# A change to a kernel

A Trainium2 kernel in raw Bass. Each change is traced through the code before it is run; then its result is given, and at the end why.

## The inputs

From the reference program:

~~~python
kernel_name = 'mk_sandwich_d1_jaxref_r4_669de5'
~~~

The reference program's inputs, by name, type and shape:

~~~text
L0_attn_x: float32 [1, 4096, 256]
L0_attn_w_qkv: float32 [256, 768]
L0_attn_b_qkv: float32 [768]
L0_attn_w_proj: float32 [256, 256]
L0_attn_b_proj: float32 [256]
L0_ffn_q_proj_w: float32 [128, 256]
L0_ffn_router_w: float32 [48, 128]
L0_ffn_aux_keys: float32 [1024, 128]
L0_ffn_aux_values: float32 [1024, 256]
L0_ffn_reliability_mask: float32 [1024]
L0_ffn_unc_w1: float32 [64, 256]
L0_ffn_unc_b1: float32 [64]
L0_ffn_unc_w2: float32 [1, 64]
L0_ffn_unc_b2: float32 [1]
L0_ffn_gate_w1: float32 []
L0_ffn_gate_bias: float32 []
~~~

## The kernel

This version passes the check below. Parts that the changes do not touch are left out, as marked.

~~~python
from contextlib import ExitStack
import concourse.bass as bass
from concourse import mybir
F32 = mybir.dt.float32
BF16 = mybir.dt.bfloat16
F32R = mybir.dt.float32r
ALU = mybir.AluOpType
ACT = mybir.ActivationFunctionType
AX = mybir.AxisListType
P = 128
CH = 512
EPS = 1e-5
# ... lines 13 to 18 left out
def sandwich_kernel(nc, x, w_qkv, b_qkv, w_proj, b_proj, q_proj_w, router_w, aux_keys, aux_values,
                    reliability_mask, unc_w1, unc_b1, unc_w2, unc_b2, gate_w1, gate_bias, out):
    _, T, C = x.shape
    H = 16
    D = C // H
    NT = T // P
    NC = T // CH
    TPC = CH // P
# ... lines 27 to 38 left out
    KG = NT
    AHEAD = 2
    PAIRS = NC // 2
    ITS = H * PAIRS
    LEAD = 8
# ... lines 44 to 46 left out
    SRING = 3
    S_BANK = [4, 5, 6]
# ... lines 49 to 63 left out
    RUS = 64
# ... lines 65 to 67 left out
    out_t = out[0].rearrange("(t p) c -> p t c", p=P)
    parts_dram = nc.dram_tensor("qk_parts", (2, 2, C, T), F32, kind="Internal").ap()
    with ExitStack() as ctx:
        def sb(name, shape, dt=F32):
            return ctx.enter_context(nc.sbuf_tensor(name, shape, dt))
        def sem(name):
            return ctx.enter_context(nc.semaphore(name))
        ps = ctx.enter_context(nc.psum_tensor("ps", [P, 8, CH], F32))
        x_sb = sb("x_sb", [P, NT, C])
# ... lines 77 to 86 left out
        v_head = sb("v_head", [P, NB, NT, 32])
# ... lines 88 to 93 left out
        mv = sb("mv", [P, TPC, 2])
        rstd = sb("rstd", [P, TPC])
        veps = sb("veps", [P, TPC])
        minus_half = sb("minus_half", [P, TPC])
# ... lines 98 to 114 left out
        ru = work[:, 6144:6656]
        g1T = k_raw[:, 2048:2560]
        o2 = [work[:, 1024 * b:1024 * (b + 1)].rearrange("p (t c) -> p t c", t=TPC) for b in range(4)]
        res = [v.rearrange("p (t c) -> p t c", t=TPC) for v in (k_raw[:, 2560:3584], v_head_flat[:, 0:1024])]
        picked_flat = [q_raw[:, 1024 * (b + 2):1024 * (b + 3)] for b in range(2)]
# ... lines 120 to 126 stand in the diff
        bproj = k_raw[:, 7680:8192].rearrange("p (a c) -> p a c", a=2)
        keys = q_raw[:, 4096:5120].rearrange("p (v c) -> p v c", v=NV)
# ... lines 129 to 134 left out
        ones = q_raw[:, 7232:7360]
        small = q_raw[:, 7360:7424]
        rbias, u2w, u2b, gw, gb = (small[:, i:i + 1] for i in range(5))
        lvs, lvm, lvr = (small[:, i:i + 1] for i in range(5, 8))
        nbias, wsum, wrec = (small[:, i:i + TPC] for i in range(8, 8 + 3 * TPC, TPC))
        lv, learned, gate, gtmp = (q_raw[:, i:i + NT] for i in range(7424, 7424 + 4 * NT, NT))
        top8 = q_raw[:, 7552:7584].rearrange("p (i e) -> p i e", i=TPC)
        o_mv = q_raw[:, 7584:7616].rearrange("p (b t s) -> p b t s", b=4, s=2)
        o_rstd, o_nmean, o_shift = (q_raw[:, i:i + 16].rearrange("p (b t) -> p b t", b=4) for i in range(7616, 7664, 16))
        hvar = q_raw[:, 7664:7664 + NT]
# ... lines 145 to 150 stand in the diff
        wqkv_in = sem("wqkv_in")
        w_in = sem("w_in")
# ... lines 153 to 185 left out
        comb_used = sem("comb_used")
# ... lines 187 to 194 left out
        w3_e = sem("w3_e")
        pow_own = sem("pow_own")
        aT_psum = sem("aT_psum")
        aT_ready = sem("aT_ready")
        y_psum = sem("y_psum")
        y_own = sem("y_own")
        y_evac = sem("y_evac")
# ... lines 202 to 205 left out
        hT_ready = sem("hT_ready")
        r_psum = sem("r_psum")
        r_ready = sem("r_ready")
        u_ready = sem("u_ready")
        l_psum = sem("l_psum")
        l_ready = sem("l_ready")
# ... lines 212 to 214 left out
        e_ready = sem("e_ready")
# ... lines 216 to 218 left out
        wT_ready = sem("wT_ready")
        agg_psum = sem("agg_psum")
        agg_ready = sem("agg_ready")
        lv_ready = sem("lv_ready")
        lv_own = sem("lv_own")
        lvt_ready = sem("lvt_ready")
        lvt_used = sem("lvt_used")
        hv_own = sem("hv_own")
        hv_done = sem("hv_done")
        g_own = sem("g_own")
        g_e = sem("g_e")
        g_a = sem("g_a")
        o_own = sem("o_own")
        o_var = sem("o_var")
        o_rs = sem("o_rs")
# ... lines 234 to 239 stand in the diff
        block = ctx.enter_context(nc.Block())
        @block.sync
        def _(sp):
            for c in range(NC):
                sp.dma_start(x_sb[:, TPC * c:TPC * (c + 1), :], x_t[:, TPC * c:TPC * (c + 1), :]).then_inc(x_in[min(c, 2)], 16)
            with sp.Fori(0, NC) as c:
                for g in range(4):
                    sp.wait_ge(split_done, c * 4 + (g + 1 + CREDIT[split_done]))
                    dst = parts_dram[g // 2, :, (g % 2) * P:(g % 2 + 1) * P, bass.ds(c * CH, CH)]
                    sp.dma_start(dst.rearrange("r f t -> f r t"), qk_part[:, g, :, :]).then_inc(parts_out[g], 16)
# ... lines 250 to 254 left out
            def load_stack(h, b, after):
                for n, (row, pq, pk) in enumerate(zip(SLOT_ROW, SLOT_Q, SLOT_K)):
                    for m, (stack, qk, part) in enumerate(((k_stack, 1, pk), (q_stack, 0, pq))):
                        sp.wait_ge(pv_done, after + (2 * n + m) * LOAD_EVERY)
                        sp.dma_start(stack[row:row + D, b, 0:T].bitcast(F32), parts_dram[qk, part, h * D:(h + 1) * D, :]
                                     ).then_inc(stack_in[b], 16)
            for g in (0, 2, 1, 3):
                sp.wait_ge(parts_out[g], 16 * (NC + 1))
# ... lines 263 to 268 left out
            sp.wait_ge(pv_done, (ITS - PAIRS) * KG + CREDIT[pv_done])
            sp.wait_ge(w3_init, 5)
            for dst, src in (
# ... lines 272 to 278 left out
                (rbias[RUS:RUS + F1, :], unc_b1.rearrange("(f a) -> f a", a=1)),
                (u2w[RUS:RUS + F1, :], unc_w2.rearrange("a f -> f a")),
                (u2b, unc_b2.partition_broadcast(P)),
                (gw, gate_w1.partition_broadcast(P)),
                (gb, gate_bias.partition_broadcast(P)),
                (rkT[MASKROW:MASKROW + 1, :], reliability_mask.rearrange("(a n) -> a n", a=1)),
# ... lines 285 to 295 stand in the diff
            pool.dma_start(bqk, b_qkv[0:2 * C].rearrange("(g p) -> p g", p=P), allow_slow_non_contiguous=True).then_inc(w_in, 16)
            for a in range(2):
                pool.dma_start(bv[:, a, :], b_qkv[2 * C:3 * C].partition_broadcast(P)).then_inc(w_in, 16)
            pool.memset(minus_half[:], -0.5).then_inc(consts, 1)
# ... lines 300 to 306 left out
            for s, n in CREDIT.items():
# ... lines 308 to 312 left out
            def powers(n, own, rs):
                pool.sem_inc(pool_passed, 1)
                pool.tensor_scalar(veps[:, 0:TPC], mv[:, 0:TPC, 1], EPS, None, ALU.add).then_inc(own, 1)
                pool.wait_ge(own, n)
                pool.tensor_tensor(rstd[:, 0:TPC], veps[:, 0:TPC], minus_half[:, 0:TPC], ALU.pow).then_inc(rs, 1)
# ... lines 318 to 341 left out
            with pool.Fori(0, NC) as c:
                for j in range(2):
                    pool.wait_ge(v_evac, c * 2 + (j + 1 + CREDIT[v_evac]))
                    pair = v_rows[:, bass.ds(c * TPC + 2 * j, 2), :]
# ... lines 346 to 375 left out
            pool.wait_ge(pv_done, (ITS - PAIRS) * KG + CREDIT[pv_done])
            pool.memset(rkT, 0.0).then_inc(w3_init, 1)
            pool.memset(ones, 1.0).then_inc(w3_init, 1)
# ... lines 379 to 383 left out
            with pool.Fori(H * NC - NC + AHEAD, H * NC) as c:
# ... lines 385 to 389 left out
            def normed_variance(c):
                pool.wait_ge(rs_ready, c * 2 + 2)
                pool.tensor_tensor(veps[:, :], rstd[:, :], rstd[:, :], ALU.mult).then_inc(hv_own, 1)
                pool.wait_ge(hv_own, c + 1)
                pool.tensor_tensor(hvar[:, TPC * c:TPC * (c + 1)], veps[:, :], mv[:, :, 1], ALU.mult).then_inc(hv_done, 1)
# ... lines 395 to 420 stand in the diff
            act.activation(lead[:, :], ident[:, 0:1], ACT.Copy)
            def move_xnT(c):
                act.wait_ge(t_ready, c + 1)
                act.activation(xnT[:, bass.ds(c, 1), :, :].rearrange("p a k t -> p (a k) t"), ps[:, 0:2, :],
# ... lines 425 to 442 left out
            def copy_xnT(c, b):
                act.wait_ge(v_ready, c * 2 + (CREDIT[v_ready] - 2))
# ... lines 445 to 459 left out
            def move_max_row(b, c, n, m):
                act.wait_ge(mrow_ready, n + 1 + CREDIT[mrow_ready])
                bank = S_BANK[(row_at[m] if n is not m else m - 2) % SRING]
                act.activation(q_stack[MROW:MROW + MROWS, b, bass.ds(c * CH, CH)], ps[0:MROWS, bank, :],
                               ACT.Copy).then_inc(mrow_done, 1)
            def exponential(g, a, it):
# ... lines 466 to 468 left out
                bank = S_BANK[score_at[2 * g + a] % SRING]
                act.activation(probs[:, g % DEPTH, a, :], ps[:, bank, :], ACT.Exp, scale=SCALE).then_inc(exp_done, 1)
            def move_aT(c):
                act.wait_ge(aT_psum, c + 1)
                act.activation(aT[:, :, :], ps[:, 0:2, :], ACT.Copy).then_inc(aT_ready, 1)
            def move_hT(c):
                act.wait_ge(hT_psum, c + 1)
                act.activation(hT, ps[:, 0:2, :], ACT.Copy).then_inc(hT_ready, 1)
            def move_ru(c):
                act.wait_ge(r_psum, c + 1)
                act.activation(ru, ps[:, 3, :], ACT.Identity, bias=rbias).then_inc(r_ready, 1)
            def move_o(it):
                act.wait_ge(pv_done, it * KG + (KG + CREDIT[pv_done]))
                act.wait_ge(comb_ready, it + 1)
                act.activation(o_sb[:, :], ps[:, O_BANK, 0:QH], ACT.Copy).then_inc(o_evac, 1)
            def attend(it, next_row, moves={}):
# ... lines 485 to 501 left out
                for a in range(2):
                    exponential(g, a, 0)
# ... lines 504 to 511 stand in the diff
                act.wait_ge(r_ready, c + 1)
                act.activation(g1T[RUS:RUS + F1, :], ru[RUS:RUS + F1, :], ACT.Gelu).then_inc(u_ready, 1)
            def exponentials(n):
# ... lines 515 to 521 stand in the diff
                if n >= 2:
                    act.wait_ge(agg_psum, n - 1)
                act.activation(wT2[n % 2], ps[:, 0:2, :], ACT.Copy).then_inc(wT_ready, 1)
# ... lines 525 to 598 stand in the diff
                return x_sb[:, bass.ds(c * TPC + i, 1), :].rearrange("p a c -> p (a c)")
            def x_stats(c):
                tile_stats(lambda i: x_tile(c, i), c, st_own).then_inc(st_done, 1)
            def norm_chunk(c):
                dve.wait_ge(rstd_done, c + 1)
                for i in range(TPC):
                    dve.tensor_scalar(xn[:, i, :], x_tile(c, i), mv[:, i, 0:1], rstd[:, i:i + 1],
                                      ALU.subtract, ALU.mult).then_inc(xn_ready, 1)
            def split(c, g):
                dve.wait_ge(f_ready, c * 8 + (2 * (g + 1) + CREDIT[f_ready]))
# ... lines 609 to 626 left out
            with dve.Fori(0, NC - 2) as c:
# ... lines 628 to 631 left out
            def combine_used(it, bank, pair, h):
                o = ps[:, bank, 0:2 * P].rearrange("p (i e) -> p i e", i=2)[:, :, 0:4 * (D + 1)].rearrange(
                    "p i (a d) -> p i a d", a=4)
# ... lines 635 to 641 stand in the diff
                for p in pieces:
                    k, mi = p % 16, first + p // 16
                    slot = (p + turn + (it is not None and p > COMB_AFTER)) % 2
                    if k == 0:
                        dve.wait_ge(negmax_ready, mi + CREDIT[negmax_ready])
# ... lines 647 to 649 left out
                    if p == COMB_AFTER and it is not None:
                        combine_used(it, 2 * turn, pair, h)
                    if k == 15:
                        dve.wait_ge(max_used, mi * 16 + (16 + CREDIT[max_used]))
                        dve.wait_ge(nmparts_ready, mi + CREDIT[nmparts_ready])
                        dve.tensor_reduce(negmax[:, :], partial[:, :, :], AX.X, ALU.max,
                                          negate=True).then_inc(negmax_ready, 1)
            def h_tile(c, i):
                return v_rows[:, c * TPC + i, :]
# ... lines 659 to 665 stand in the diff
                                  bproj, ALU.add).then_inc(y_evac, 1)
            def projected_stats(c):
                dve.wait_ge(y_evac, 2 * c + 2)
                if c > 0:
                    dve.wait_ge(hv_done, c)
                tile_stats(lambda i: h_tile(c, i), c * 4, y_own).then_inc(var_ready, 1)
            def add_block(c):
                dve.wait_ge(rs_ready, 2 * c + 1)
                for i in range(TPC):
                    last = dve.tensor_scalar(h_tile(c, i), h_tile(c, i), mv[:, i, 0:1], rstd[:, i:i + 1],
                                             ALU.subtract, ALU.mult)
                last.then_inc(y_own, 1)
                dve.wait_ge(y_own, c * 4 + 2)
                xc = x_sb[:, TPC * c:TPC * (c + 1), :]
                dve.tensor_tensor(xc, xc, v_rows[:, TPC * c:TPC * (c + 1), :], ALU.add).then_inc(y_own, 1)
            def block_stats(c):
                dve.wait_ge(y_own, c * 4 + 3)
                tile_stats(lambda i: block_x(c, i), c * 4 + 3, y_own).then_inc(var_ready, 1)
            def norm_block(c):
                dve.wait_ge(rs_ready, 2 * c + 2)
                for i in range(TPC):
                    last = dve.tensor_scalar(h_tile(c, i), block_x(c, i), mv[:, i, 0:1], rstd[:, i:i + 1],
                                             ALU.subtract, ALU.mult)
# ... lines 689 to 695 stand in the diff
                dve.wait_ge(top_ready, n + 1)
                dve.tensor_scalar(nbias[:, i:i + 1], top8[:, i, 0:1], -RSQ, None, ALU.mult)
                dve.match_replace(picked[n % 2], top8[:, i, :], sc, TAKEN).then_inc(picked_ready, 1)
            def weigh(n):
                i = n % TPC
                dve.wait_ge(e_ready, n + 1)
                dve.wait_ge(picked_ready, n + 1)
                dve.scalar_tensor_tensor(out=wts_flat[n % 2], in0=picked_flat[n % 2], scalar=TAKEN, in1=wts_flat[n % 2],
                                         op0=ALU.is_equal, op1=ALU.mult,
                                         accum_out=wsum[:, i:i + 1]).then_inc(w_sum, 1)
                dve.wait_ge(w_sum, n + 1)
                dve.reciprocal(wrec[:, i:i + 1], wsum[:, i:i + 1]).then_inc(wr_ready, 1)
            def keep_agg(n):
                dve.wait_ge(agg_psum, n + 1)
                dve.wait_ge(wr_ready, n + 1)
                dve.tensor_scalar(attn_rows[:, n, :], ps[:, 2, 0:C], wrec[:, n % TPC:n % TPC + 1], None,
                                  ALU.mult).then_inc(agg_ready, 1)
            def keep_learned(c):
                dve.wait_ge(l_psum, c + 1)
                dve.tensor_scalar(learned[:, TPC * c:TPC * (c + 1)], ps[:, 2 if c == 0 else 3, 0:TPC], u2b, None,
                                  ALU.add).then_inc(l_ready, 1)
            def mean_log():
                dve.wait_ge(lvt_ready, 1)
                dve.tensor_scalar(lvm, ps[:, 3, 0:1], 1.0 / T, 1e-6, ALU.mult, ALU.add).then_inc(lvt_used, 1)
                dve.wait_ge(lvt_used, 1)
# ... lines 721 to 727 stand in the diff
                dve.reciprocal(gate[:, lo:hi], gtmp[:, lo:hi]).then_inc(g_own, 1)
                dve.wait_ge(g_own, own + 2)
                dve.scalar_tensor_tensor(out=lv[:, lo:hi], in0=gate[:, lo:hi], scalar=2.5, in1=lv[:, lo:hi],
                                         op0=ALU.mult, op1=ALU.add).then_inc(g_own, 1)
                dve.wait_ge(g_own, own + 3)
# ... lines 733 to 767 stand in the diff
            dve.tensor_copy(wcat[:, :, RUS:RUS + F1], ps[:, 2, P:P + CC * F1].rearrange("p (k n) -> p k n", k=CC)
                            ).then_inc(w3_e, 1)
            dve.wait_ge(w3_t, 2)
            dve.tensor_copy(rkT[0:RD, :].rearrange("p (a n) -> p a n", a=2), ps[0:RD, 0:2, :]).then_inc(w3_e, 1)
            dve.tensor_copy(wcat[:, :, 0:RD], ps[:, 2, 2 * P:3 * P].rearrange("p (k n) -> p k n", k=CC)[:, :, 0:RD]
                            ).then_inc(w3_e, 1)
            combine_used(ITS - 1, 3, PAIRS - 2, H - 1)
            projected(0, 0)
            projected(0, 1)
            projected_stats(0)
# ... lines 778 to 873 stand in the diff
                for i in range(TPC):
                    for k in range(CC):
                        last = pe.transpose(ps[:, k, P * i:P * (i + 1)], src[:, i, P * k:P * (k + 1)], ident[:, :])
# ... lines 877 to 931 left out
            def score(g, a, it, b, j, rows):
                if g == 0:
                    pe.wait_ge(mrow_done, it * 2 + (a + 1 + CREDIT[mrow_done]))
                bank = bank_free(it, score_at[2 * g + a], rows)
# ... lines 936 to 973 left out
            def attend(it, b, j, ahead, following, extra={}):
# ... lines 975 to 998 left out
            def attend_head(h, b, last=False):
                first = h * PAIRS
# ... lines 1001 to 1005 left out
            def next_loaded(h, b, n):
                first = attend_head(h, b)
# ... lines 1008 to 1037 left out
            def route_weights():
# ... lines 1039 to 1045 left out
            def attn_transpose(c, free, n):
                pe.wait_ge(free, n)
                pe.wait_ge(comb_used, ITS - PAIRS + 2 + c // 2 + CREDIT[comb_used])
                transpose_chunk(attn_rows[:, TPC * c:TPC * (c + 1), :], aT_psum)
            def project_out(c, j, bank, free, n):
                pe.wait_ge(aT_ready, c + 1)
                pe.wait_ge(free, n)
                for a in range(2):
                    i = 2 * j + a
                    for k in range(CC):
                        last = pe.matmul(ps[:, bank, C * a:C * (a + 1)], aT[:, k, P * i:P * (i + 1)], wproj[:, k, :],
                                         start=(k == 0), stop=(k == CC - 1))
                last.then_inc(y_psum, 1)
            def norm_transpose(c, free, n):
                pe.wait_ge(free, n)
                pe.wait_ge(h_ready, c + 1)
                transpose_chunk(v_rows[:, TPC * c:TPC * (c + 1), :], hT_psum)
            def route(c, free, n):
                pe.wait_ge(free, n)
                pe.wait_ge(hT_ready, c + 1)
                for k in range(CC):
                    last = pe.matmul(ps[:, 3, :], wcat[:, k, :], hT[:, k, :], start=(k == 0), stop=(k == CC - 1))
                last.then_inc(r_psum, 1)
            def learn(c, bank, free, n):
                pe.wait_ge(free, n)
                pe.wait_ge(u_ready, c + 1)
                for i in range(TPC):
                    last = pe.matmul(ps[:, bank, i:i + 1], g1T[RUS:RUS + F1, P * i:P * (i + 1)], u2w[RUS:RUS + F1, :],
                                     start=True, stop=True)
# ... lines 1075 to 1085 stand in the diff
                pe.wait_ge(free, count)
                pe.wait_ge(w_sum, n + 1)
                for v in range(NV):
                    last = pe.transpose(ps[:, v // 4, P * (v % 4):P * (v % 4 + 1)], wts_flat[n % 2][:, P * v:P * (v + 1)],
                                        ident[:, :])
                last.then_inc(wT_psum, 1)
            def aggregate(n):
                pe.wait_ge(wT_ready, n + 1)
                if n == 0:
                    pe.wait_ge(l_ready, 1)
                else:
                    pe.wait_ge(agg_ready, n)
                for v in range(NV):
                    last = pe.matmul(ps[:, 2, 0:C], wT[n % 2][:, v, :], values[:, v, :],
                                     start=(v == 0), stop=(v == NV - 1))
                last.then_inc(agg_psum, 1)
# ... lines 1102 to 1151 stand in the diff
                if ahead + 1 < NC:
# ... lines 1153 to 1189 stand in the diff
def kernel(**inputs):
    import numpy as np
# ... lines 1192 to 1202 left out
    result = run_bass_kernel_spmd(nc, [arrays], core_ids=[0])
    return result.results[0]["out"]
~~~

## The check

Each version is built for the chip and then run in the instruction-level simulator with its race detector on. The run must end, and the outputs must be finite and agree with the reference within bounds. A version can fail by a data race, a semaphore race, a deadlock, NaN or inf, wrong values, a read of memory that it has not written, or a refusal by the build. The simulator fills memory that was never written with NaN and refuses most reads of bytes that still belong to an earlier tile.

## Change 1, to the kernel above

~~~diff
--- before.py
+++ after.py
@@ -120,7 +120,6 @@
         wts_flat = [k_raw[:, 1024 * b:1024 * (b + 1)] for b in range(2)]
         picked = [v.rearrange("p (a n) -> p a n", a=2) for v in picked_flat]
         wts = [v.rearrange("p (a n) -> p a n", a=2) for v in wts_flat]
-        sc_bank = [4, 6]
         values = k_raw[:, 4096:6144].rearrange("p (v c) -> p v c", v=NV)
         rkT = k_raw[:, 6144:7168]
         wproj = k_raw[:, 7168:7680].rearrange("p (k n) -> p k n", k=CC)
@@ -145,6 +144,11 @@
         wT_flat = [q_raw[:, 1024 * b:1024 * (b + 1)] for b in range(2)]
         wT = [v.rearrange("p (v t) -> p v t", v=NV) for v in wT_flat]
         wT2 = [v.rearrange("p (a n) -> p a n", a=2) for v in wT_flat]
+        def sc_banks(n):
+            first = 0 if n == 0 else 4 if n % 2 else 6
+            return ps[:, first:first + 2, :]
+        PIECES = [(c, 0, TPC) for c in range(NC - 1)] + [(NC - 1, 0, 2), (NC - 1, 2, TPC)]
+        GATES = [(0, NC // 2 + 1), (NC // 2 + 1, NC - 1), (NC - 1, NC)]
         attn_rows = attn[:, :].rearrange("p (t c) -> p t c", c=C)
         attn_pairs = attn[:, :].rearrange("p (q a i h d) -> p q h i a d", q=PAIRS, a=4, i=2, h=H)
         x_in = [sem(f"x_in{c}") for c in range(3)]
@@ -234,6 +238,7 @@
         o_pow = sem("o_pow")
         z_ready = sem("z_ready")
         res_ready = sem("res_ready")
+        last_ready = sem("last_ready")
         out_done = [sem("out_done0"), sem("out_done1")]
         CREDIT = {exp_done: SRING, max_used: 2, pv_done: 4, o_evac: 1, comb_used: 1, nmparts_ready: 1, negmax_ready: 1,
                   mrow_ready: 1, mrow_done: 1, f_ready: 8, split_done: 4, v_evac: 2, v_ready: 4}
@@ -285,11 +290,14 @@
                 (values, aux_values.rearrange("(v p) d -> p v d", p=P)),
             ):
                 sp.dma_start(dst, src, allow_slow_non_contiguous=True).then_inc(w3_in, 16)
-            for c in range(NC):
-                sp.wait_ge(res_ready, c + 1)
-                sp.dma_start(out_t[:, TPC * c:TPC * (c + 1), :], res[c % 2]).then_inc(out_done[c % 2], 16)
+            for p, (c, lo, hi) in enumerate(PIECES):
+                if p < NC:
+                    sp.wait_ge(res_ready, p + 1)
+                else:
+                    sp.wait_ge(last_ready, 1)
+                sp.dma_start(out_t[:, TPC * c + lo:TPC * c + hi, :], res[c % 2][:, lo:hi, :]).then_inc(out_done[c % 2], 16)
             for b in range(2):
-                sp.wait_ge(out_done[b], 16 * (NC // 2))
+                sp.wait_ge(out_done[b], 16 * sum(c % 2 == b for c, _, _ in PIECES))
         @block.gpsimd
         def _(pool):
             pool.dma_start(wqkv, w_qkv.rearrange("(k p) n -> p k n", p=P)).then_inc(wqkv_in, 16)
@@ -395,26 +403,29 @@
             for c in range(NC):
                 block_powers(c)
                 normed_variance(c)
-            def result_powers(c):
+            def result_powers(p):
+                c, lo, hi = PIECES[p]
                 b = c % 4
-                pool.wait_ge(o_var, c + 1)
+                pool.wait_ge(o_var, p + 1)
                 pool.sem_inc(pool_passed, 1)
-                pool.tensor_scalar(veps[:, :], o_mv[:, b, :, 1], EPS, None, ALU.add).then_inc(o_pow, 1)
-                pool.wait_ge(o_pow, c * 2 + 1)
-                pool.tensor_tensor(o_rstd[:, b, :], veps[:, :], minus_half[:, :], ALU.pow).then_inc(o_pow, 1)
-                pool.wait_ge(o_pow, c * 2 + 2)
-                pool.tensor_tensor(o_shift[:, b, :], o_nmean[:, b, :], o_rstd[:, b, :], ALU.mult).then_inc(o_rs, 1)
-            def add_result(c):
-                pool.wait_ge(z_ready, c + 1)
+                pool.tensor_scalar(veps[:, lo:hi], o_mv[:, b, lo:hi, 1], EPS, None, ALU.add).then_inc(o_pow, 1)
+                pool.wait_ge(o_pow, p * 2 + 1)
+                pool.tensor_tensor(o_rstd[:, b, lo:hi], veps[:, lo:hi], minus_half[:, lo:hi], ALU.pow).then_inc(o_pow, 1)
+                pool.wait_ge(o_pow, p * 2 + 2)
+                pool.tensor_tensor(o_shift[:, b, lo:hi], o_nmean[:, b, lo:hi], o_rstd[:, b, lo:hi],
+                                   ALU.mult).then_inc(o_rs, 1)
+            def add_result(p):
+                c, lo, hi = PIECES[p]
+                pool.wait_ge(z_ready, p + 1)
                 if c >= 2:
                     pool.wait_ge(out_done[c % 2], 16 * (c // 2))
                 pool.sem_inc(pool_passed, 1)
-                pool.tensor_tensor(res[c % 2], o2[c % 4], x_sb[:, TPC * c:TPC * (c + 1), :], ALU.add).then_inc(res_ready, 1)
+                pool.tensor_tensor(res[c % 2][:, lo:hi, :], o2[c % 4][:, lo:hi, :], x_sb[:, TPC * c + lo:TPC * c + hi, :],
+                                   ALU.add).then_inc(res_ready, 1)
             result_powers(0)
-            for c in range(NC):
-                if c + 1 < NC:
-                    result_powers(c + 1)
-                add_result(c)
+            for p in range(1, len(PIECES)):
+                result_powers(p)
+                add_result(p - 1)
         @block.scalar
         def _(act):
             act.wait_ge(primed, 1)
@@ -504,8 +515,9 @@
             for it in range(ITS - 1):
                 h, j = (it + 1) // PAIRS, (it + 1) % PAIRS
                 attend(it, ((h + 1) % NB, 2 * j))
-            attend(ITS - 1, None, {11: lambda: move_aT(0), 17: lambda: move_aT(1), 23: lambda: move_aT(2),
-                                   28: lambda: move_hT(0), KG - 1: lambda: move_ru(0)})
+            attend(ITS - 1, None, {8: lambda: move_aT(0), 12: lambda: move_aT(1), 16: lambda: move_aT(2),
+                                   20: lambda: move_aT(3), 24: lambda: move_aT(4), 26: lambda: move_hT(0),
+                                   28: lambda: move_ru(0)})
             def gelu(c):
                 if c > 0:
                     act.wait_ge(l_psum, c)
@@ -515,7 +527,7 @@
                 act.wait_ge(picked_ready, n + 1)
                 if n >= 2:
                     act.wait_ge(wT_psum, n - 1)
-                act.activation(wts[n % 2], ps[:, sc_bank[n % 2]:sc_bank[n % 2] + 2, :], ACT.Exp,
+                act.activation(wts[n % 2], sc_banks(n), ACT.Exp,
                                bias=nbias[:, n % TPC:n % TPC + 1], scale=RSQ).then_inc(e_ready, 1)
             def move_wT(n):
                 act.wait_ge(wT_psum, n + 1)
@@ -525,74 +537,76 @@
             def log_variance():
                 act.wait_ge(hv_done, NC)
                 act.activation(lv, hvar, ACT.Ln, bias=1.0).then_inc(lv_ready, 1)
-            def gate_exp(of, after, n):
+            def gate_exp(batch, of, after, n):
+                lo, hi = (TPC * c for c in GATES[batch])
                 act.wait_ge(after, n)
-                act.activation(gtmp[:, of[0]:of[1]], of[2][:, of[0]:of[1]], ACT.Exp, scale=-1.0).then_inc(g_e, 1)
-            def normalise(c):
-                act.wait_ge(o_rs, c + 1)
-                for i in range(TPC):
+                act.activation(gtmp[:, lo:hi], of[:, lo:hi], ACT.Exp, scale=-1.0).then_inc(g_e, 1)
+            def normalise(p):
+                c, lo, hi = PIECES[p]
+                act.wait_ge(o_rs, p + 1)
+                for i in range(lo, hi):
                     last = act.activation(o2[c % 4][:, i, :], o2[c % 4][:, i, :], ACT.Identity,
                                           bias=o_shift[:, c % 4, i:i + 1], scale=o_rstd[:, c % 4, i:i + 1])
                 last.then_inc(z_ready, 1)
+            exponentials(0)
             gelu(0)
-            exponentials(0)
-            move_hT(1)
             exponentials(1)
-            for c in range(NC - 2):
+            for c in range(NC - 1):
                 n = c * TPC
                 move_wT(n)
+                move_hT(c + 1)
+                if c == 4:
+                    log_variance()
+                    gate_exp(0, learned, l_ready, GATES[0][1])
                 exponentials(n + 2)
-                if c > 0:
-                    move_hT(c + 1)
                 move_wT(n + 1)
                 move_ru(c + 1)
-                if c + 3 < NC:
-                    move_aT(c + 3)
+                if c + 5 < NC:
+                    move_aT(c + 5)
+                gelu(c + 1)
+                if c == 4:
+                    gate_exp(0, gate, g_a, 1)
+                if c == 6:
+                    gate_exp(1, gate, g_a, 2)
                 exponentials(n + 3)
-                gelu(c + 1)
                 move_wT(n + 2)
+                if c == 5:
+                    normalise(0)
+                if c == 6:
+                    normalise(3)
                 exponentials(n + 4)
                 move_wT(n + 3)
+                if c == 5:
+                    normalise(1)
+                    gate_exp(1, learned, l_ready, GATES[1][1])
+                if c == 6:
+                    normalise(4)
                 exponentials(n + 5)
-            n = (NC - 2) * TPC
-            log_variance()
-            gate_exp((0, n + TPC, learned), l_ready, NC - 1)
+                if c == 5:
+                    normalise(2)
+            n = (NC - 1) * TPC
             move_wT(n)
+            normalise(5)
+            gate_exp(2, learned, l_ready, GATES[2][1])
             exponentials(n + 2)
-            move_hT(NC - 1)
             move_wT(n + 1)
-            move_ru(NC - 1)
+            gate_exp(2, gate, g_a, 3)
             exponentials(n + 3)
-            gate_exp((0, n + TPC, gate), g_a, 1)
-            gelu(NC - 1)
             move_wT(n + 2)
-            exponentials(n + 4)
+            normalise(6)
             move_wT(n + 3)
-            exponentials(n + 5)
-            n = (NC - 1) * TPC
-            gate_exp((n, NT, learned), l_ready, NC)
-            move_wT(n)
-            exponentials(n + 2)
-            normalise(0)
-            move_wT(n + 1)
-            exponentials(n + 3)
-            gate_exp((n, NT, gate), g_a, 2)
-            normalise(1)
-            move_wT(n + 2)
-            normalise(2)
-            move_wT(n + 3)
-            for c in range(3, NC):
-                normalise(c)
+            normalise(7)
+            normalise(8)
         @block.vector
         def _(dve):
-            def tile_stats(src, n, own, mv_tiles=mv):
+            def tile_stats(src, n, own, mv_tiles=mv, lo=0, hi=TPC):
                 dve.sem_inc(dve_passed, 1)
-                for i in range(TPC):
+                for i in range(lo, hi):
                     last = dve.bn_stats(stats[:, i, :], src(i))
                 last.then_inc(own, 1)
                 dve.wait_ge(own, n + 1)
                 dve.sem_inc(dve_passed, 1)
-                for i in range(TPC):
+                for i in range(lo, hi):
                     last = dve.bn_aggr(mv_tiles[:, i, :], stats[:, i, :])
                 return last
             def x_tile(c, i):
@@ -635,7 +649,7 @@
                 dve.wait_ge(comb_ready, it + 1)
                 dve.reciprocal(rinv[:, :, :], o[:, :, :, D]).then_inc(rinv_done, 1)
                 dve.wait_ge(rinv_done, it + 1)
-                dve.tensor_tensor(attn_pairs[:, pair, bass.ds(h, 1), :, :, :].rearrange("p o i a d -> p (o i) a d"),
+                dve.tensor_tensor(attn_pairs[:, pair, h, :, :, :],
                                   o[:, :, :, 0:D], rinv[:, :, :].unsqueeze(3).to_broadcast([P, 2, 4, D]),
                                   ALU.mult).then_inc(comb_used, 1)
             def row_max(first, pieces, it, turn, pair=0, h=0):
@@ -659,7 +673,7 @@
             def block_x(c, i):
                 return x_sb[:, c * TPC + i, :]
             def projected(c, j):
-                bank = 2 + j if c < 2 else 3
+                bank = 2 + j if c < 4 else 3
                 dve.wait_ge(y_psum, 2 * c + j + 1)
                 at = c * TPC + 2 * j
                 dve.tensor_tensor(v_rows[:, at:at + 2, :], ps[:, bank, :].rearrange("p (a c) -> p a c", a=2),
@@ -689,7 +703,7 @@
                 last.then_inc(h_ready, 1)
             def take_top(n):
                 i = n % TPC
-                sc = ps[:, sc_bank[n % 2]:sc_bank[n % 2] + 2, :]
+                sc = sc_banks(n)
                 dve.wait_ge(sc_psum, n + 1)
                 dve.sem_inc(dve_passed, 1)
                 dve.max(top8[:, i, :], sc).then_inc(top_ready, 1)
@@ -721,7 +735,10 @@
                 dve.reciprocal(lvr, lvm).then_inc(g_own, 1)
                 dve.wait_ge(g_own, 1)
                 dve.tensor_scalar(lv, lv, lvr, 0.5, ALU.mult, ALU.mult).then_inc(g_own, 1)
-            def gate_argument(lo, hi, own, batch):
+            def gate_argument(batch):
+                lo, hi = (TPC * c for c in GATES[batch])
+                own = 2 + 6 * batch
+                dve.wait_ge(g_own, own)
                 dve.wait_ge(g_e, 2 * batch + 1)
                 dve.tensor_scalar(gtmp[:, lo:hi], gtmp[:, lo:hi], 1.0, None, ALU.add).then_inc(g_own, 1)
                 dve.wait_ge(g_own, own + 1)
@@ -733,35 +750,35 @@
                 dve.tensor_scalar(lv[:, lo:hi], lv[:, lo:hi], 0.0, 5.0, ALU.max, ALU.min).then_inc(g_own, 1)
                 dve.wait_ge(g_own, own + 4)
                 dve.tensor_scalar(gate[:, lo:hi], lv[:, lo:hi], gw, gb, ALU.mult, ALU.add).then_inc(g_a, 1)
-            def gate_value(lo, hi, own, batch):
+            def gate_value(batch):
+                lo, hi = (TPC * c for c in GATES[batch])
+                own = 6 + 6 * batch
                 dve.wait_ge(g_e, 2 * batch + 2)
                 dve.tensor_scalar(gtmp[:, lo:hi], gtmp[:, lo:hi], 1.0, None, ALU.add).then_inc(g_own, 1)
                 dve.wait_ge(g_own, own + 1)
                 dve.reciprocal(gate[:, lo:hi], gtmp[:, lo:hi]).then_inc(g_own, 1)
                 dve.wait_ge(g_own, own + 2)
-            def result(c):
+            def result(p):
+                c, lo, hi = PIECES[p]
                 b = c % 4
-                if c >= 4:
+                if c >= 4 and lo == 0:
                     dve.wait_ge(res_ready, c - 3)
-                dve.wait_ge(agg_ready, TPC * (c + 1))
-                for i in range(TPC):
+                dve.wait_ge(agg_ready, TPC * c + hi)
+                for i in range(lo, hi):
                     n = c * TPC + i
                     last = dve.scalar_tensor_tensor(out=o2[b][:, i, :], in0=attn_rows[:, n, :], scalar=gate[:, n:n + 1],
                                                     in1=h_tile(c, i), op0=ALU.mult, op1=ALU.add)
                 last.then_inc(o_own, 1)
-                dve.wait_ge(o_own, 3 * c + 1)
-                tile_stats(lambda i: o2[b][:, i, :], 3 * c + 1, o_own, o_mv[:, b, :, :]).then_inc(o_own, 1)
-                dve.wait_ge(o_own, 3 * c + 3)
-                dve.tensor_scalar(o_nmean[:, b, :], o_mv[:, b, :, 0], -1.0, None, ALU.mult).then_inc(o_var, 1)
-            with dve.Fori(0, AHEAD) as c:
+                dve.wait_ge(o_own, 3 * p + 1)
+                tile_stats(lambda i: o2[b][:, i, :], 3 * p + 1, o_own, o_mv[:, b, :, :], lo, hi).then_inc(o_own, 1)
+                dve.wait_ge(o_own, 3 * p + 3)
+                dve.tensor_scalar(o_nmean[:, b, lo:hi], o_mv[:, b, lo:hi, 0], -1.0, None, ALU.mult).then_inc(o_var, 1)
+            for c in range(AHEAD):
                 row_max(c, range(16), None, 0)
             row_max(AHEAD, range(LEAD), None, 0)
-            row_max(AHEAD, range(LEAD, LEAD + 32), 0, 0, PAIRS - 1, H - 1)
-            with dve.Fori(0, H - 1) as h:
-                for j in range(PAIRS):
-                    row_max(h * (2 * PAIRS) + (2 * j + 2 + AHEAD), range(LEAD, LEAD + 32), h * PAIRS + (j + 1), (j + 1) % 2, j, h)
-            row_max((ITS - 3) * 2 + AHEAD, range(LEAD, LEAD + 32), ITS - 3, 1, 0, H - 1)
-            row_max((ITS - 2) * 2 + AHEAD, range(LEAD, 32), ITS - 2, 0, 1, H - 1)
+            for it in range(ITS - 1):
+                h, j = (it - 1) // PAIRS % H, (it - 1) % PAIRS
+                row_max(it * 2 + AHEAD, range(LEAD, LEAD + 32 if it < ITS - 2 else 32), it, it % 2, j, h)
             dve.wait_ge(w3_t, 1)
             dve.tensor_copy(keysT.rearrange("p (a n) -> p a n", a=2), ps[:, 0:2, :]).then_inc(w3_e, 1)
             dve.tensor_copy(routT, ps[:, 2, 0:RD]).then_inc(w3_e, 1)
@@ -778,96 +795,113 @@
             add_block(0)
             block_stats(0)
             projected(1, 0)
+            norm_block(0)
             projected(1, 1)
-            norm_block(0)
             projected_stats(1)
             add_block(1)
+            projected(2, 0)
             block_stats(1)
+            projected(2, 1)
             norm_block(1)
+            projected_stats(2)
+            add_block(2)
+            projected(3, 0)
+            block_stats(2)
+            projected(3, 1)
+            norm_block(2)
+            projected_stats(3)
+            add_block(3)
+            block_stats(3)
             take_top(0)
-            projected(2, 0)
             combine_used(ITS, S_BANK[2], PAIRS - 1, H - 1)
+            norm_block(3)
             weigh(0)
             keep_learned(0)
             take_top(1)
-            projected(2, 1)
-            projected_stats(2)
-            weigh(1)
-            add_block(2)
-            take_top(2)
-            block_stats(2)
-            keep_agg(0)
-            weigh(2)
-            norm_block(2)
-            take_top(3)
-            keep_agg(1)
-            weigh(3)
-            take_top(4)
-            keep_agg(2)
-            weigh(4)
-            keep_learned(1)
-            take_top(5)
-            for c in range(1, NC - 2):
-                n, ahead = c * TPC, c + 2
-                keep_agg(n - 1)
-                weigh(n + 1)
+            def tile_turn(n):
+                if n >= 1:
+                    keep_agg(n - 1)
+                if n + 1 < NT:
+                    weigh(n + 1)
+            for c in range(4):
+                n, ahead = c * TPC, c + 4
+                tile_turn(n)
+                if c > 0:
+                    norm_block(ahead - 1)
                 projected(ahead, 0)
                 take_top(n + 2)
-                keep_agg(n)
+                tile_turn(n + 1)
                 projected(ahead, 1)
-                weigh(n + 2)
                 projected_stats(ahead)
                 take_top(n + 3)
-                keep_agg(n + 1)
+                tile_turn(n + 2)
                 add_block(ahead)
-                weigh(n + 3)
+                take_top(n + 4)
+                tile_turn(n + 3)
                 block_stats(ahead)
-                take_top(n + 4)
-                keep_agg(n + 2)
-                norm_block(ahead)
-                weigh(n + 4)
                 keep_learned(c + 1)
                 take_top(n + 5)
-            n = (NC - 2) * TPC
-            keep_agg(n - 1)
-            weigh(n + 1)
+            n = 4 * TPC
+            tile_turn(n)
+            norm_block(NC - 1)
             dve.wait_ge(lv_ready, 1)
             dve.reduce_sum(lvs, lv, axis=AX.X).then_inc(lv_own, 1)
             take_top(n + 2)
+            tile_turn(n + 1)
             mean_log()
-            keep_agg(n)
-            weigh(n + 2)
-            gate_argument(0, n + TPC, 2, 0)
+            gate_argument(0)
             take_top(n + 3)
-            keep_agg(n + 1)
-            weigh(n + 3)
-            gate_value(0, n + TPC, 6, 0)
+            tile_turn(n + 2)
+            gate_value(0)
             take_top(n + 4)
+            tile_turn(n + 3)
             result(0)
-            keep_agg(n + 2)
-            weigh(n + 4)
-            keep_learned(NC - 1)
+            keep_learned(5)
             take_top(n + 5)
+            n = 5 * TPC
+            tile_turn(n)
             result(1)
-            n = (NC - 1) * TPC
-            keep_agg(n - 1)
-            weigh(n + 1)
-            gate_argument(n, NT, 8, 1)
             take_top(n + 2)
+            tile_turn(n + 1)
+            take_top(n + 3)
+            tile_turn(n + 2)
             result(2)
-            keep_agg(n)
-            weigh(n + 2)
+            take_top(n + 4)
+            tile_turn(n + 3)
+            keep_learned(6)
+            take_top(n + 5)
+            n = 6 * TPC
+            tile_turn(n)
+            gate_argument(1)
+            take_top(n + 2)
+            tile_turn(n + 1)
+            result(3)
             take_top(n + 3)
-            gate_value(n, NT, 12, 1)
-            result(3)
-            keep_agg(n + 1)
-            weigh(n + 3)
+            tile_turn(n + 2)
             result(4)
+            take_top(n + 4)
+            tile_turn(n + 3)
+            gate_value(1)
+            keep_learned(7)
+            take_top(n + 5)
+            n = 7 * TPC
+            tile_turn(n)
             result(5)
-            keep_agg(n + 2)
+            take_top(n + 2)
+            tile_turn(n + 1)
+            gate_argument(2)
+            take_top(n + 3)
+            tile_turn(n + 2)
             result(6)
-            keep_agg(n + 3)
+            gate_value(2)
+            tile_turn(n + 3)
             result(7)
+            keep_agg(NT - 1)
+            result(8)
+            c, lo, hi = PIECES[-1]
+            dve.wait_ge(z_ready, len(PIECES))
+            dve.tensor_tensor(res[c % 2][:, lo:hi, :], o2[c % 4][:, lo:hi, :], x_sb[:, TPC * c + lo:TPC * c + hi, :],
+                              ALU.add).then_inc(last_ready, 1)
         @block.tensor
         def _(pe):
             def transpose_chunk(src, done):
@@ -1075,11 +1109,11 @@
                 last.then_inc(l_psum, 1)
             def lookup_scores(n):
                 pe.wait_ge(r_ready, n // TPC + 1)
-                if n >= 2:
+                if n >= 3:
                     pe.wait_ge(e_ready, n - 1)
                 i = n % TPC
                 for a in range(2):
-                    last = pe.matmul(ps[:, sc_bank[n % 2] + a, :], ru[0:RUS, P * i:P * (i + 1)],
+                    last = pe.matmul(sc_banks(n)[:, a, :], ru[0:RUS, P * i:P * (i + 1)],
                                      rkT[0:RUS, CH * a:CH * (a + 1)], start=True, stop=True)
                 last.then_inc(sc_psum, 1)
             def transpose_picked(n, free, count):
@@ -1102,50 +1136,58 @@
             attend_head(H - 1, 0, True)
             attend(ITS - 2, 0, PAIRS - 2, chunks_ahead(0, PAIRS - 2, True), (0, PAIRS - 1, []))
             attend(ITS - 1, 0, PAIRS - 1, [], None,
-                   {2: transpose_weights, 6: route_weights,
-                    10: lambda: attn_transpose(0, w3_e, 4),
-                    13: lambda: project_out(0, 0, 2, w3_e, 5),
-                    14: lambda: project_out(0, 1, 3, comb_used, ITS + CREDIT[comb_used]),
-                    16: lambda: attn_transpose(1, aT_ready, 1),
-                    19: lambda: project_out(1, 0, 2, y_evac, 1),
-                    20: lambda: project_out(1, 1, 3, y_evac, 2),
-                    22: lambda: attn_transpose(2, aT_ready, 2),
-                    27: lambda: norm_transpose(0, aT_ready, 3),
-                    30: lambda: route(0, y_evac, 4)})
-            lookup_scores(0)
-            project_out(2, 0, 3, r_ready, 1)
+                   {2: transpose_weights, 5: route_weights,
+                    7: lambda: attn_transpose(0, w3_e, 4),
+                    9: lambda: project_out(0, 0, 2, w3_e, 5),
+                    10: lambda: project_out(0, 1, 3, comb_used, ITS + CREDIT[comb_used]),
+                    11: lambda: attn_transpose(1, aT_ready, 1),
+                    13: lambda: project_out(1, 0, 2, y_evac, 1),
+                    14: lambda: project_out(1, 1, 3, y_evac, 2),
+                    15: lambda: attn_transpose(2, aT_ready, 2),
+                    17: lambda: project_out(2, 0, 2, y_evac, 3),
+                    18: lambda: project_out(2, 1, 3, y_evac, 4),
+                    19: lambda: attn_transpose(3, aT_ready, 3),
+                    21: lambda: project_out(3, 0, 2, y_evac, 5),
+                    22: lambda: project_out(3, 1, 3, y_evac, 6),
+                    23: lambda: attn_transpose(4, aT_ready, 4),
+                    25: lambda: norm_transpose(0, aT_ready, 5),
+                    27: lambda: route(0, y_evac, 8),
+                    30: lambda: lookup_scores(0)})
+            lookup_scores(1)
             combine(ITS, S_BANK[2])
-            learn(0, 2, y_evac, 3)
-            project_out(2, 1, 3, y_evac, 5)
+            learn(0, 2, y_evac, 7)
             pe.wait_ge(comb_used, ITS + 1 + CREDIT[comb_used])
-            lookup_scores(1)
-            norm_transpose(1, hT_ready, 1)
-            transpose_picked(0, hT_ready, 2)
-            lookup_scores(2)
-            aggregate(0)
-            transpose_picked(1, wT_ready, 1)
-            lookup_scores(3)
-            route(1, y_evac, 6)
-            attn_transpose(3, wT_ready, 2)
-            aggregate(1)
-            transpose_picked(2, aT_ready, 4)
-            lookup_scores(4)
-            learn(1, 3, r_ready, 2)
-            aggregate(2)
-            transpose_picked(3, wT_ready, 3)
-            lookup_scores(5)
-            aggregate(3)
-            for c in range(1, NC - 2):
-                n, ahead = c * TPC, c + 2
-                transpose_picked(n, wT_ready, n)
+            for c in range(NC):
+                n, ahead = c * TPC, c + 4
+                if c == 0:
+                    transpose_picked(n, e_ready, 1)
+                else:
+                    transpose_picked(n, wT_ready, n)
                 lookup_scores(n + 2)
-                project_out(ahead, 0, 3, l_ready, c + 1)
+                if ahead < NC:
+                    if c == 0:
+                        project_out(ahead, 0, 3, r_ready, 1)
+                    else:
+                        project_out(ahead, 0, 3, l_ready, c + 1)
+                if c + 1 < NC:
+                    norm_transpose(c + 1, wT_ready, n + 1)
                 aggregate(n)
-                norm_transpose(c + 1, wT_ready, n + 1)
-                project_out(ahead, 1, 3, y_evac, 2 * ahead + 1)
-                transpose_picked(n + 1, hT_ready, c + 2)
+                if ahead < NC:
+                    project_out(ahead, 1, 3, y_evac, 2 * ahead + 1)
+                if c + 1 < NC:
+                    transpose_picked(n + 1, hT_ready, c + 2)
+                else:
+                    transpose_picked(n + 1, wT_ready, n + 1)
                 lookup_scores(n + 3)
-                route(c + 1, y_evac, 2 * ahead + 2)
+                if ahead < NC:
+                    route(c + 1, y_evac, 2 * ahead + 2)
+                elif ahead == NC:
+                    pe.wait_ge(l_ready, c + 1)
+                    pe.wait_ge(lv_own, 1)
+                    pe.matmul(ps[:, 3, 0:1], ones, lvs, start=True, stop=True).then_inc(lvt_ready, 1)
+                    route(c + 1, lvt_used, 1)
+                elif c + 1 < NC:
+                    route(c + 1, l_ready, c + 1)
                 if ahead + 1 < NC:
                     attn_transpose(ahead + 1, wT_ready, n + 2)
                 aggregate(n + 1)
@@ -1153,37 +1195,14 @@
                     transpose_picked(n + 2, aT_ready, ahead + 2)
                 else:
                     transpose_picked(n + 2, wT_ready, n + 2)
-                lookup_scores(n + 4)
-                learn(c + 1, 3, r_ready, c + 2)
+                if c + 1 < NC:
+                    lookup_scores(n + 4)
+                    learn(c + 1, 3, r_ready, c + 2)
                 aggregate(n + 2)
                 transpose_picked(n + 3, wT_ready, n + 3)
-                lookup_scores(n + 5)
+                if c + 1 < NC:
+                    lookup_scores(n + 5)
                 aggregate(n + 3)
-            c, n = NC - 2, (NC - 2) * TPC
-            transpose_picked(n, wT_ready, n)
-            lookup_scores(n + 2)
-            aggregate(n)
-            norm_transpose(c + 1, wT_ready, n + 1)
-            pe.wait_ge(l_ready, c + 1)
-            pe.wait_ge(lv_own, 1)
-            pe.matmul(ps[:, 3, 0:1], ones, lvs, start=True, stop=True).then_inc(lvt_ready, 1)
-            transpose_picked(n + 1, hT_ready, c + 2)
-            lookup_scores(n + 3)
-            route(c + 1, lvt_used, 1)
-            aggregate(n + 1)
-            transpose_picked(n + 2, wT_ready, n + 2)
-            lookup_scores(n + 4)
-            learn(c + 1, 3, r_ready, c + 2)
-            aggregate(n + 2)
-            transpose_picked(n + 3, wT_ready, n + 3)
-            lookup_scores(n + 5)
-            aggregate(n + 3)
-            n = (NC - 1) * TPC
-            for i in range(TPC):
-                transpose_picked(n + i, wT_ready, n + i)
-                if i < 2:
-                    lookup_scores(n + 2 + i)
-                aggregate(n + i)
 INPUTS = ["L0_attn_x", "L0_attn_w_qkv", "L0_attn_b_qkv", "L0_attn_w_proj", "L0_attn_b_proj", "L0_ffn_q_proj_w",
           "L0_ffn_router_w", "L0_ffn_aux_keys", "L0_ffn_aux_values", "L0_ffn_reliability_mask", "L0_ffn_unc_w1",
           "L0_ffn_unc_b1", "L0_ffn_unc_w2", "L0_ffn_unc_b2", "L0_ffn_gate_w1", "L0_ffn_gate_bias"]
~~~

### Trace

Step 1. Hunks in order.
- `sc_bank` goes; `sc_banks(n)` gives banks 0-1 for n=0, 4-5 for odd n, 6-7 for even n. `PIECES` has 9 entries (chunk 7 is halved) and `GATES` three batches.
- New semaphore `last_ready`.
- sync: output DMAs run per piece; the final waits become 4 and 5 DMAs.
- gpsimd: `result_powers(p)` and `add_result(p)` work on slices; the pool adds pieces 0-7 only.
- scalar: moves in the last attention come earlier (aT 0-4, hT 0, ru 0); the tail loop is rewritten.
- vector: `combine_used` takes an integer h; `projected` uses bank 2+j for c<4; `row_max` is unrolled; the tail is rewritten; the last add into `res` moves to this engine.
- tensor: four output projections and `lookup_scores(0)` run inside the last attention; one loop over NC.

Sizes: `KG = NT` with v_rows, GATES and LEAD consistent with NC=8, TPC=4, NT=32, PAIRS=4, ITS=64.

Step 2. Unrolled `row_max`. Old loop: it = 4h+j+1, first = 8h+2j+4 = 2·it+2, turn (j+1)%2 = it%2. New: `it * 2 + AHEAD`, `it % 2`, the same. it=0 gives (-1)//4%16 = 15 and j=3, which is H-1 and PAIRS-1. it=61 gives (15, 0); it=62 gives (15, 1) with `range(8, 32)`. `attn_pairs[:, pair, h, :, :, :]` is [P, 2, 4, D], matching the other operands. Equal to the old code.

Step 3. Score banks. `lookup_scores(0)` writes banks 0-1 after `r_ready` 1; `move_ru(0)` follows `move_hT(0)` on scalar, and `route(0)` waited for `hT_ready` 1, so these banks have been read out. The next writer is `transpose_picked(0, e_ready, 1)`; `exponentials(0)` waited for `picked_ready` 1, so both the vector and scalar reads are over. n=1 writes 4-5, after the tensor queue's last attention matmuls, which consume the exponentials of those banks. n=2 writes 6-7 after `pe.wait_ge(comb_used, ITS + 1 + CREDIT[comb_used])`. From n=3, `e_ready >= n-1` covers tile n-2, the previous user of the pair. The banks hold.

Step 4. Banks 2 and 3. `project_out(c,0,2,y_evac,2c-1)` for c=1..3 waits 1, 3, 5, the count after `projected(c-1,0)`; bank 3 waits 2, 4, 6. `route(0, y_evac, 8)` follows `projected(3,1)`; `learn(0, 2, y_evac, 7)` follows `projected(3,0)`. `project_out(4,0,3,r_ready,1)` follows the move of ru. In the loop at c=1: bank 3 passes from `l_ready` 2 to y_evac 11, y_evac 12, then `r_ready` 3. At c=4, the mean's matmul waits `l_ready` 5, and `route(5, lvt_used, 1)` waits for its reader. Each reuse has a wait.

Step 5. Do the earlier moves hang? On tensor, `attn_transpose(0)` stands at 7, its move on scalar at 8, the user at 9; likewise 11/12/13, 15/16/17, 19/20/21, 23/24/25, then 25/26/27 and 27/28/30. The tensor queue waits for moves at lower indices. The placement of scores within `attend`, and that of `combine` for ITS-1 which `project_out(0,1)` at 10 needs, are left out, so these gaps cannot be closed fully.

Step 6. Tail order. c=0: scalar does `exponentials(0)`, `gelu(0)`, `exponentials(1)`; vector does `take_top(0)`, `combine_used`, `weigh(0)`, `keep_learned(0)`, `take_top(1)`; no cycle, since `learn(0)` needs only gelu(0). c=4: `log_variance` needs hv_done 8, whose `block_stats(7)` is in vector turn c=3; `l_ready` 5 comes at the end of that turn. `weigh(18)` then needs `exponentials(18)`, which comes after those without needing it. c=5: `gate_exp(1, learned, l_ready, 7)` needs `keep_learned(6)`, which stands after `tile_turn(23)`; that needs `exponentials(24)`, issued earlier. c=7: `gate_argument(2)` needs `g_e` 5, issued before `exponentials(30)`, and `tile_turn(29)` before it needs only `exponentials(30)`, which waits on `take_top(30)`; that closes.
g_own: 2, then 4+2 per batch, matching `2 + 6 * batch` and `6 + 6 * batch`.

Step 7. `mv` reuse: `norm_block(4)` runs in turn c=1 before `projected_stats(5)`, and `projected_stats(c)` waits `hv_done` c. Good for all chunks. hT, ru and aT are rewritten only after a tensor increment that lies behind their last readers, and the Trainium skill states that matmuls complete in program order.

Step 8. Output slots. `res[c % 2]` has two buffers. Pieces 1, 3, 5, 7 and 8 all use `res[1]`, which is `v_head_flat[:, 0:1024]`. Piece 5's DMA reads `res[1][:, 0:4, :]`. Piece 7 is written by the pool after `pool.wait_ge(out_done[c % 2], 16 * (c // 2))`, that is out_done[1] >= 48, so DMAs 1, 3 and 5 have landed.
Piece 8 is written on the vector engine: `dve.wait_ge(z_ready, len(PIECES))`, then `dve.tensor_tensor(res[c % 2][:, lo:hi, :], ...)`, rows 2:4 of `res[1]`. Does z_ready 9 imply out_done[1] >= 48?

Step 9. Follow it back. z_ready 9 comes from `normalise(8)`, which waits o_rs 9, from `result_powers(8)`. The pool loop at p=8 issues `result_powers(p)` first and `add_result(p - 1)`, i.e. add_result(7), second. So o_rs 9 precedes the wait for 48. What the pool has waited for by then: add_result(5) waits out_done[1] >= 32 (pieces 1 and 3), add_result(6) waits out_done[0] >= 48 (pieces 0, 2, 4). Piece 5's completion is in neither.

Step 10. Another path? The vector engine waits `res_ready` only as `c - 3`, at most 4, in `result(7)`; that is the pool's add, not a DMA. `result(8)` has lo=2 and waits no res_ready. Nothing on vector or scalar waits on `out_done`. The sync queue issues DMA 5 after res_ready 6, but issuing is not finishing; the Trainium skill's DMA page makes the completion semaphore the only order an author has. The read of rows 2:4 by DMA 5 and the vector write to them are unordered.

Step 11. Other parts of the split. `o2[3][:, 2:4, :]`: res_ready 4 was waited in result(7), covering add_result(3). The last DMA waits last_ready 1; final out_done waits are 64 and 80, matching 4 and 5 DMAs. Rows 0:2 and 2:4 are disjoint between pieces 7 and 8.

Step 12. Weighing. The one fault found is the write-after-read on `res[1]` rows 2:4 between the vector engine's last add and the output DMA of piece 5. It lies in the code's ordering on every schedule, although in time the DMA is probably long over, so values would come out right; a detector that goes by ordering should report it. The unseen `attend` order leaves a smaller risk of a hang. Forecast: a data race.

Verdict before the run: it fails with a data race (chance of passing: 10 in 100).

### Result

The version failed with a data race.

~~~text
RaceCondition: Single-core race (core 0)
WRITE(v_head) without proper synchronization with prior op READ(v_head) that updates out_done1 to 48, but this WRITE only waited on out_done1 >= 32. The prior op is SDMA packets on HWDGE queue of SP (qSPDynamicHW) engines 0,1,2,3,4,5,6,7,8,9,10,11,12,13,14,15 (#251 on engine 0).
Prior Instruction I-507 :  SP DMACopy wait:S[res_ready]>=6 out=[dt.float32@out_set+655360:[[256, 128], [32768, 4], [1, 256]]] in=[dt.float32@v_head_set:[[2048, 128], [256, 4], [1, 256]]] queue=qSPDynamicHW mode=Copy oob_is_err=True cce_op=AluOpType.bypass single_packet=False ant_dge_precooked=True  update:S[out_done1]+=16
Current Instruction I-18308 : DVE TensorTensor wait:S[z_ready]>=9 out=[dt.float32@v_head_set+512:[[2048, 128], [1, 512]]] in=[dt.float32@work_set+3584:[[6656, 128], [1, 512]], dt.float32@x_sb_set+7680:[[8192, 128], [1, 512]]] op=AluOpType.add  update:S[last_ready]++1
~~~

## Trying a fix

Steps 8 to 10 found this fault. I-18308 is the vector add of piece 8 into `res[1]` rows 2:4 (`v_head_set+512`), ordered only by `z_ready` 9 and so by `out_done1` 32. I-507 is piece 5's output DMA, landed at 48. The vector engine must wait for 48.

~~~diff
--- before.py
+++ after.py
@@ -900,4 +900,5 @@
             result(8)
             c, lo, hi = PIECES[-1]
+            dve.wait_ge(out_done[c % 2], 16 * (c // 2))
             dve.wait_ge(z_ready, len(PIECES))
             dve.tensor_tensor(res[c % 2][:, lo:hi, :], o2[c % 4][:, lo:hi, :], x_sb[:, TPC * c + lo:TPC * c + hi, :],
~~~

With c = 7 the new line waits for `out_done[1]` at 48, the completions of pieces 1, 3 and 5. Piece 7's DMA may increment before the wait, but it follows `add_result(7)`, which itself waited for 48, so its increment cannot stand in for an earlier one. Piece 8's DMA follows the add. None of the three needs this vector add, so no cycle arises. A fault hidden behind the reported one remains the smaller risk. Chance of passing: 92 in 100.

The patched version passed the check.

The run confirms that a wait for 48 on the vector engine removes the reported race and that no other fault shows in the simulator; the patched version was not run on a chip. The patch cures the fault. It gives up only the freedom to start the last add before DMA 5 has landed, and keeps the split. Issuing `add_result(7)` before `result_powers(8)` would also order the two, but was not tried.

## Why change 1 failed

The rule that decides the case is in the message, and the Trainium skill's DMA page supports it: the full completion count is the evidence that a DMA has finished. Before the change every add into `res` stood in `add_result`, from chunk 2 on after `pool.wait_ge(out_done[c % 2], 16 * (c // 2))`.

A chip has the same missing order and could send piece 8's data to chunk 5's rows; likely rare, because much work lies between (not run).

The trace in hindsight. Steps 8 to 10 decided it, and they hold. Two claims are false, both in step 6. It says `tile_turn(29)` "needs only `exponentials(30)`"; its `keep_agg(28)` also waits for `agg_psum` 29 and `wr_ready` 29. These close, since `move_wT(28)` is issued before `exponentials(30)` and `weigh(28)` stands in `tile_turn(27)`, earlier on the vector queue. It also says `learn(0)` "needs only gelu(0)"; `learn(0, 2, y_evac, 7)` also waits for `y_evac` 7, which `projected(3, 0)` raises earlier on the vector queue, so no cycle follows. Step 5 rested on the left-out `attend`, and step 3's n=1 case likewise on unseen score code. The doubt about a hang concerns lines that the patched version keeps, and it passed. Step 12's "values would come out right" is a guess.

To carry over. When the last write into a double-buffered output moves to another engine, check that the new engine's own waits reach the completion of the DMA that last read that buffer; trace which wait was issued before each increment it relies on.
